# A change to a kernel

A Trainium2 kernel in raw Bass. Each change is traced through the code before it is run; then its result is given, and at the end why.

## The inputs

From the reference program:

~~~python
kernel_name = 'mk_gnn_preln_d4_gnn_r8_9b9afd'
~~~

The reference program's inputs, by name, type and shape:

~~~text
x: float32 [1250, 512]
src: int32 [20000]
dst: int32 [20000]
L0_gnn_W_l: float32 [512, 512]
L0_gnn_b_l: float32 [512]
L0_gnn_W_r: float32 [512, 512]
L0_gnn_gamma: float32 [512]
L0_gnn_beta: float32 [512]
L1_gnn_norm1_g: float32 [512]
L1_gnn_norm1_b: float32 [512]
L1_gnn_norm2_g: float32 [512]
L1_gnn_norm2_b: float32 [512]
L1_gnn_W_conv: float32 [512, 512]
L1_gnn_b_conv: float32 [512]
L1_gnn_Wq: float32 [512, 512]
L1_gnn_Wk: float32 [512, 512]
L1_gnn_Wv: float32 [512, 512]
L1_gnn_Wo: float32 [512, 512]
L1_gnn_proj: float32 [256, 64]
L2_gnn_Ws: float32 [8, 512, 64]
L2_gnn_Wb: float32 [8, 64]
L2_gnn_a_w: float32 [8, 128]
L2_gnn_a_b: float32 [8]
L3_gnn_W: float32 [512, 1536]
~~~

## The kernel

This version passes the check below. Parts that the changes do not touch are left out, as marked.

~~~python
from contextlib import ExitStack
import concourse.bass as bass
from concourse import mybir
ALU = mybir.AluOpType
ACT = mybir.ActivationFunctionType
AX = mybir.AxisListType.X
F32, BF16, F16 = mybir.dt.float32, mybir.dt.bfloat16, mybir.dt.float16
I32, I16 = mybir.dt.int32, mybir.dt.int16
RMAX = bass.bass_isa.ReduceOp.max
N, E, D = 1250, 20000, 512
TILES, ROWS = 10, 125
KD = D // 128
CHUNK = 125
PAIRS = E // (2 * CHUNK)
H, DH = 8, 64
VA = DH + 1
NPERF, MPERF = 256, 256
PB = NPERF // 128
EPS, KEPS = 1e-5, 1e-6
NEG = -1e30
CAP = 1e30
LEAD = 3
MAX_STEPS3 = ((), (), (0,), (1, 2), (3,), (4, 5), (6,), (7,), (8, 9), ())
HS = 2048.0
EXACT16 = 2048.0
TINY = 1e-30
HEAD_HALF = 5
SIZE = {F32: 4, I32: 4, BF16: 2, F16: 2, I16: 2}
def wide_matmul(pe, ps, rows, lhsT, rhs, start, stop):
    for lo, hi in ((0, 512), (512, 1024), (1024, N)):
        mm = pe.matmul(ps[0:rows, lo:hi], lhsT, rhs[:, lo:hi], start=start, stop=stop, skip_group_check=True)
    return mm
def block_at(ps, rows, t):
    at = 512 * (t // 4) + ROWS * (t % 4)
    return ps[0:rows, at:at + ROWS]
def blocks_out(copy, dst, ps, rows):
    banks = ps[0:rows, :].rearrange("p (b c) -> p b c", b=3)
    copy(dst[:, 0:1000].rearrange("p (b c) -> p b c", b=2), banks[:, 0:2, 0:500])
    return copy(dst[:, 1000:N], banks[:, 2, 0:250])
def gnn_program(nc, a, out, layers=4):
    ctx = ExitStack()
    with ctx:
        def sb(name, shape, dt=F32):
            return ctx.enter_context(nc.sbuf_tensor(name, shape, dt))
        def sem(name):
            return ctx.enter_context(nc.semaphore(name))
        x_nm = sb("x_nm", [128, TILES, D])
# ... lines 48 to 63 left out
        bl_c, ga0_c, be0_c, g1_c, b1_c, g2_c, b2_c, bc_c = [vec[:, i, :] for i in range(8)]
        bns = sb("bns", [128, KD, 3, 6])
        bnv = sb("bnv", [128, KD, 2])
        scl = sb("scl", [128, KD])
        shf = sb("shf", [128, KD])
# ... lines 69 to 94 left out
        AW = 31584
        arena = sb("arena", [128, AW])
        def region(off, shape, dt=F32):
            n = 1
            for s in shape:
                n *= s
            words = (n * SIZE[dt] + 3) // 4
            assert off + words <= AW, (off, words)
            v = arena[:, off:off + words]
            if dt != F32:
                v = v.bitcast(dt)
            if len(shape) == 2:
                v = v.rearrange("p (a b) -> p a b", a=shape[0])
            if len(shape) == 3:
                v = v.rearrange("p (a b c) -> p a b c", a=shape[0], b=shape[1])
            return v
        h_nm = region(0, [TILES, D])
        hT = region(5120, [KD, N])
        rdeg_b = region(10120, [N])
        pos_b = region(11370, [N])
        h_pair = [region(2560 * i, [TILES, D], F16) for i in range(2)]
        h32 = [region(12620 + 512 * i, [D]) for i in range(2)]
        G = 13644
        hot_src = region(10120, [2, 2, N], BF16)
        hot_dst = region(G, [2, 2, 128], BF16)
        cnt_f = [region(G + 1400 + 1250 * i, [N]) for i in range(2)]
        iota_h = region(G + 3900, [N], F16)
        e_raw = region(G + 4530, [2, 2 * CHUNK], I32)
        e_f = region(G + 5030, [2, 2 * CHUNK])
        e_col = region(G + 5530, [2, PAIRS, 2])
        pair_mm = region(G + 5900, [2])
        pair_row = arena[0:1, G + 6000:G + 6160]
        tile_lo = arena[0:1, G + 6160:G + 6170]
        up_row = arena[0:1, G + 6200:G + 6280]
        down_row = arena[0:1, G + 6280:G + 6360]
        flag = [arena[0:1, G + 6400 + 800 * i:G + 7200 + 800 * i].rearrange("p (t q) -> p t q", t=TILES)
                for i in range(2)]
        bnd = arena[0:1, G + 8000:G + 8080].rearrange("p (r t) -> p r t", r=8)
        aggT = region(G, [KD, N])
        yT = region(G + 5000, [KD, N])
# ... lines 135 to 138 left out
        oT = region(G + 16500, [KD, NPERF])
# ... lines 140 to 171 left out
        psW = [ctx.enter_context(nc.psum_tensor(f"wide{i}", [128, 1536], F32)) for i in range(2)]
        small = ctx.enter_context(nc.psum_tensor("small", [128, 1024], F32))
        psS = [small[:, 0:512], small[:, 512:1024]]
        def acc_view(ps):
            return ps[0:ROWS, 0:1024].rearrange("p (u c) -> p u c", u=2)[:, :, 0:HEAD_HALF * VA].rearrange(
                "p u (t d) -> p u t d", d=VA)
# ... lines 178 to 188 left out
        S = {n: sem(n) for n in names}
        block = ctx.enter_context(nc.Block())
        class Order:
            def __init__(self, eng, semaphore):
                self.eng, self.sem, self.base, self.n = eng, semaphore, 0, 0
            def __call__(self, ins):
                self.n += 1
                ins.then_inc(self.sem, 1)
                self.eng.wait_ge(self.sem, self.base + self.n)
        def phase_end(eng, n):
            eng.drain().then_inc(S["phase_done"], 1)
            eng.wait_ge(S["phase_done"], 5 * n)
        def s0_use(h, t):
            return TILES // 2 + (TILES + 1) * h + t + 2
        def s1_use(h, t):
            return TILES * h - TILES // 2 + t + 1
        def split_cols(eng, done, dst, rest, src):
            part = [dst[:, i, :] if len(dst.shape) == 3 else dst[:, :, i, :] for i in range(3)]
            done(eng.tensor_copy(part[0], src))
            done(eng.tensor_tensor(rest, src, part[0], ALU.subtract))
            done(eng.tensor_copy(part[1], rest))
            return eng.tensor_tensor(part[2], rest, part[1], ALU.subtract)
        def h_tiles(l):
            return TILES * min(l, 2) + KD * max(l - 2, 0)
        def has_big_count(eng):
            return eng.value_load(bounds_i[0:1, 3 * TILES:3 * TILES + 1], min_val=0, max_val=1)
        @block.sync
        def _(sp):
            col = "(k p) -> p k"
            sp.dma_start(e_raw[0:PAIRS, 0, :], a["dst"].rearrange("(p e) -> p e", p=PAIRS)).then_inc(S["edges_in"], 16)
            sp.dma_start(e_raw[0:PAIRS, 1, :], a["src"].rearrange("(p e) -> p e", p=PAIRS)).then_inc(S["edges_in"], 16)
            rows = "(k p) n -> p k n"
            sp.dma_start(w_nat[0], a["L0_gnn_W_l"].rearrange(rows, p=128)).then_inc(S["w_in"], 16)
            sp.dma_start(w_nat[1], a["L0_gnn_W_r"].rearrange(rows, p=128)).then_inc(S["w_in"], 16)
            for t in range(0, TILES, 5):
                sp.dma_start(x_nm[0:ROWS, t:t + 5, :], a["x"].rearrange("(t p) f -> p t f", p=ROWS)[:, t:t + 5, :]).then_inc(S["x_in"], 16)
            with nc.allow_non_contiguous_dma(reason="feature vectors as columns, 4 bytes a partition"):
                for i, name in enumerate(["L0_gnn_b_l", "L0_gnn_gamma", "L0_gnn_beta", "L1_gnn_norm1_g",
# ... lines 227 to 252 left out
            def stack(b, g):
                own = slice(DH * b, DH * b + DH)
                for dst, (top, low) in ((q12, (q_part[0], q_part[1])), (k11, (k_part[0], k_part[0])), (k22, (k_part[1], k_part[1])),
                                        (q13, (q_part[0], q_part[2])), (k31, (k_part[2], k_part[0]))):
                    sp.dma_start(dst[b][0:DH, :], top[own, g, :]).then_inc(S[f"stack{b}_set"], 16)
                    sp.dma_start(dst[b][DH:128, :], low[own, g, :]).then_inc(S[f"stack{b}_set"], 16)
            if layers >= 4:
                stack(0, 0)
# ... lines 261 to 265 left out
            phase_end(sp, 8)
            sp.dma_start(out.rearrange("(t p) f -> p t f", p=ROWS), x_nm[0:ROWS, :, :]).then_inc(S["stored"], 16)
            sp.wait_ge(S["stored"], 16)
        @block.gpsimd
        def _(pool):
# ... lines 271 to 278 left out
            done(pool.memset(zero_bf[:, :], 0.0))
            pool.iota(iota_h[:, :], pattern=[[1, N]], base=0, **many).then_inc(S["consts_set"], 1)
            pool.memset(half_c[:, :], 0.5)
            done(pool.memset(sel[:, :, :], 0.0))
            for r in range(3):
                done(pool.affine_select(out=sel[:, :, :], in_=sel[:, :, :], compare_op=ALU.not_equal, fill=1.0, base=-r * TILES,
                                        pattern=[[-1, TILES], [0, 128]], channel_multiplier=1))
            pool.wait_ge(S["ident_set"], 1)
            pool.tensor_copy(ident_bf[:, :], ident[:, :]).then_inc(S["sel_set"], 1)
            for t in range(TILES):
                pool.wait_ge(S["counts_f32"], t + 1)
                pool.tensor_copy(cnt[0:ROWS, t, :], cnt_f[t % 2][0:ROWS, :]).then_inc(S["counts_i16"], 1)
            phase_end(pool, 1)
            for t in range(TILES):
                pool.wait_ge(S["h_made"], t + 1)
                pool.tensor_tensor(x_nm[0:ROWS, t, :], x_nm[0:ROWS, t, :], h32[t % 2][0:ROWS, :], ALU.add).then_inc(S["x_plus_h"], 1)
            phase_end(pool, 2)
            pool.wait_ge(S["uk_max"], H)
            pool.partition_all_reduce(kmaxa[:, :], kmax[:, :], 128, RMAX).then_inc(S["kmax_all"], 1)
            phase_end(pool, 3)
            phase_end(pool, 4)
            pool.memset(v_aug[0:ROWS, :, :, DH], 1.0)
            for t in range(TILES):
                pool.wait_ge(S["wx_out"], t + 1)
                if t >= 1:
                    pool.wait_ge(S["ab_cols"], t)
                for r in range(2):
                    m = pool.tensor_tensor(a_mul[0:ROWS, r, :, :], v_aug[0:ROWS, t, :, 0:DH],
                                           a_rows[0:ROWS, :, DH * r:DH * r + DH], ALU.mult)
                m.then_inc(S["wx_mul"], 1)
            phase_end(pool, 5)
            def target_terms(h):
                pool.wait_ge(S["maxed"], TILES * (h + 1))
                z, z02 = zcol[0:ROWS, 0, :], zcol[0:ROWS, 1, :]
                done(pool.tensor_tensor(z, mcol[0:ROWS, h % 2, :], tcol[0:ROWS, h, :], ALU.add))
                done(pool.tensor_scalar(z02, z, 0.2, None, ALU.mult))
                done(pool.tensor_scalar(z, z, 0.0, 0.8, ALU.max, ALU.mult))
                done(pool.tensor_tensor(z, z, z02, ALU.add))
                pool.tensor_tensor(ucol[0:ROWS, 0, :], tcol[0:ROWS, h, :], z, ALU.subtract)
                done(pool.tensor_tensor(ucol[0:ROWS, 1, :], t02[0:ROWS, h, :], z, ALU.subtract))
                split_cols(pool, done, parts[0:ROWS, :, :, :], split_rest[0:ROWS, 0:2, :], ucol[0:ROWS, :, :]).then_inc(S["uw_cols"], 1)
# ... lines 320 to 327 left out
            def maxima_split(h):
                pool.wait_ge(S["m_made"], h + 1)
                done(pool.tensor_scalar(zcol[0:ROWS, 0, :], mcol[0:ROWS, 0, :], -1.0, None, ALU.mult))
                split_cols(pool, done, parts[0:ROWS, 0, :, :], split_rest[0:ROWS, 0, :], zcol[0:ROWS, 0, :]).then_inc(S["m_split"], 1)
# ... lines 332 to 336 left out
        def _(act):
            def copy(dst, src, **k):
                return act.activation(dst, src, ACT.Copy, **k)
            for n in range(2 * KD):
# ... lines 341 to 350 left out
                if t < TILES:
                    act.wait_ge(S["tile_counted"], t + 1)
                    if t >= 2:
                        act.wait_ge(S["counts_i16"], t - 1)
                        act.wait_ge(S["counts_turning"], 3 * (t - 1))
                    copy(cnt_f[t % 2][0:ROWS, :], psW[t % 2][0:ROWS, 0:N], accum_out=deg_col[0:ROWS, t:t + 1]).then_inc(S["counts_f32"], 1)
            act.wait_ge(S["deg_turned"], 1)
            copy(row_sb[:, 0, :], psS[1][0:3 * TILES, 0:ROWS]).then_inc(S["deg_row_out"], 1)
            roots = [0]
            def take_root(rows, cols):
                roots[0] += 1
                act.wait_ge(S["var_ready"], roots[0])
                act.activation(root[0:rows, 0:cols], var_eps[0:rows, 0:cols], ACT.Sqrt).then_inc(S["root_out"], 1)
            def upper_part(l, t):
                act.wait_ge(S["h_made"], TILES * l + t + 1)
                act.mul(h_pair[0][0:ROWS, t, :], h32[t % 2][0:ROWS, :], HS).then_inc(S["h1_made"], 1)
            def relu_norm(l):
                take_root(ROWS, TILES)
                act.wait_ge(S["ln_ready"], l + 1)
                for t in range(TILES):
                    if l < 2 and t >= 2:
                        act.wait_ge(S["h_turned"], h_tiles(l) + t - 1)
                        act.wait_ge(S["h_split"], TILES * l + t - 1)
                        if l == 0:
                            act.wait_ge(S["x_plus_h"], t - 1)
                    dst = h32[t % 2][0:ROWS, :] if l < 2 else h_nm[0:ROWS, t, :]
                    act.activation(dst, x_nm[0:ROWS, t, :], ACT.Relu, bias=nbias[0:ROWS, t:t + 1],
                                   scale=rstd[0:ROWS, t:t + 1]).then_inc(S["h_made"], 1)
                    if l < 2 and t >= 1:
                        upper_part(l, t - 1)
                if l < 2:
                    upper_part(l, TILES - 1)
            def widen(l, big):
                for half in range(2):
                    for j in range(TILES):
                        n = TILES * (2 * l + half) + j
                        if j >= 2:
                            act.wait_ge(S["cT_used"], n - 1)
                        elif n >= TILES:
                            act.wait_ge(S["agg_full"], 2 * l + half)
                        copy(cntT_16[j % 2][0:ROWS, :], cntT[0:ROWS, j, :]).then_inc(S["cT_wide"], 1)
                    with act.If(big > 0):
                        for j in range(TILES):
                            n = TILES * (2 * l + half) + j
                            if j >= 2:
                                act.wait_ge(S["lo_used"], n - 1)
                            else:
                                act.wait_ge(S["cT_used"], TILES * (2 * l + half) + TILES - 1 + j)
                            copy(cntT_16[j % 2][0:ROWS, :], cntT[0:ROWS, j, :]).then_inc(S["lo_wide"], 1)
            phase_end(act, 1)
            big = has_big_count(act)
            relu_norm(0)
            widen(0, big)
            act.wait_ge(S["vec_in"], 16 * 10)
            for f in range(KD):
                act.wait_ge(S["y_full"], f + 1)
                act.activation(yT[:, f, :], psW[f % 2][:, 0:N], ACT.Identity, bias=bl_c[:, f:f + 1]).then_inc(S["y_out"], 1)
            take_root(128, KD)
            act.wait_ge(S["y_stats"], 1)
            for f in range(KD):
                act.activation(yT[:, f, :], yT[:, f, :], ACT.Relu, bias=shf[:, f:f + 1], scale=scl[:, f:f + 1]).then_inc(S["y_scaled"], 1)
            phase_end(act, 2)
            if layers >= 2:
                relu_norm(1)
                take_root(128, KD)
                for r in range(2):
                    act.wait_ge(S["qk_full"], r + 1)
                    act.mul(qkT[:, r, :], psW[r][:, 0:KD * NPERF], DH ** -0.25).then_inc(S["qk_out"], 1)
                act.wait_ge(S["proj_turned"], 1)
                copy(projT[:, :], psW[1][:, 1024:1024 + MPERF]).then_inc(S["proj_out"], 1)
# ... lines 421 to 433 left out
                for h in range(H):
                    act.wait_ge(S["qf_turned"], h + 1)
                    copy(qfT[:, h, :], psS[h % 2][:, :]).then_inc(S["qfT_out"], 1)
                act.wait_ge(S["at_turned"], 1)
                copy(attnT.rearrange("p k n -> p (k n)"), psW[0][:, 0:KD * NPERF]).then_inc(S["atT_out"], 1)
                act.wait_ge(S["o_full"], 1)
                copy(oT.rearrange("p k n -> p (k n)"), psW[1][:, 0:KD * NPERF]).then_inc(S["o_out"], 1)
                phase_end(act, 3)
                widen(1, big)
                for f in range(KD):
                    act.wait_ge(S["conv_full"], f + 1)
                    act.activation(yT[:, f, :], psW[f % 2][:, 0:N], ACT.Relu, bias=bc_c[:, f:f + 1]).then_inc(S["conv_out"], 1)
                take_root(128, KD)
                act.wait_ge(S["y_stats"], 2)
                for f in range(KD):
                    act.activation(yT[:, f, :], yT[:, f, :], ACT.Identity, bias=shf[:, f:f + 1], scale=scl[:, f:f + 1]).then_inc(S["y_scaled"], 1)
            else:
                phase_end(act, 3)
            phase_end(act, 4)
            if layers >= 3:
                relu_norm(2)
                phase_end(act, 5)
                def b_row_in(h):
                    act.wait_ge(S["b_turned"], h + 1)
                    copy(row_sb[:, 0, :], psS[1][0:3 * TILES, 0:ROWS]).then_inc(S["b_rows"], 1)
                def b_out(h, b):
                    act.wait_ge(S["b_wide"], h + 1)
                    blocks_out(copy, b_row[b][0:ROWS, :], psW[0], ROWS).then_inc(S["b_out"], 1)
                def uw_row_in(h):
                    act.wait_ge(S["uw_turned"], h + 1)
                    copy(row_sb[:, :, :].rearrange("p r c -> p (r c)"), psS[1][0:3 * TILES, 0:2 * ROWS]).then_inc(S["uw_rows"], 1)
                def uw_out(h, b, r):
                    act.wait_ge(S["uw_wide"], 2 * h + r + 1)
                    blocks_out(copy, (u_row, w_row)[r][b][0:ROWS, :], psW[0], ROWS).then_inc(S["uw_out"], 1)
# ... lines 468 to 497 left out
            if layers >= 4:
                relu_norm(3)
                for n in range(2 * KD):
                    part, scale = ((k_part, 1.0), (q_part, DH ** -0.5))[n // KD]
                    act.wait_ge(S["proj3_full"], n + 1)
                    act.mul(part[0][:, n % KD, :], psW[n % 2][:, 0:N], scale).then_inc(S["proj3_1"], 1)
                    act.wait_ge(S["proj3_rest"], n + 1)
                    copy(part[1][:, n % KD, :], psW[n % 2][:, 0:N]).then_inc(S["proj3_2"], 1)
                phase_end(act, 7)
                def head(h):
                    act.wait_ge(S["s0_full"], s0_use(h, -1))
                    copy(row_sb[:, 0, :], psW[0][0:3 * TILES, 0:ROWS]).then_inc(S["s0_free"], 1)
                    for t in range(TILES):
                        act.wait_ge(S["s0_full"], s0_use(h, t))
                        act.wait_ge(S["prob_made"], H * TILES + h * TILES + t - 1)
                        act.activation(ex3[t % 2][0:ROWS, :], psW[0][0:ROWS, 0:N], ACT.Exp).then_inc(S["s0_free"], 1)
# ... lines 514 to 519 left out
        def _(dve):
            done = Order(dve, S["dve_done"])
            tt, ts, stt = dve.tensor_tensor, dve.tensor_scalar, dve.scalar_tensor_tensor
            def take_wait():
                dve.sem_inc(S["waits_taken"], 1)
            def x_stats(t):
                return dve.bn_stats(bn6[0:ROWS, t, :], x_nm[0:ROWS, t, :])
            dve.wait_ge(S["edges_in"], 32)
# ... lines 528 to 567 left out
            for t in range(TILES):
# ... lines 569 to 575 left out
                with dve.Fori(start, end) as n:
                    k = nc.s_assert_within(n - start + first, 0, PAIRS - 1,
                                           skip_runtime_bounds_check_because="first + (end - start) <= PAIRS by construction")
                    for g in range(2):
                        dve.wait_ge(S[f"hot{g}_free"], n + 1)
                        ts(hot_src[0:ROWS, n % 2, g, :], iota_h[0:ROWS, :], e_col[0:ROWS, 1, k, g:g + 1], None, ALU.is_equal)
                        ts(hot_dst[0:ROWS, n % 2, g, 0:ROWS], iota_h[0:ROWS, t * ROWS:(t + 1) * ROWS],
                           e_col[0:ROWS, 0, k, g:g + 1], None, ALU.is_equal).then_inc(S[f"hot{g}_made"], 1)
            roots = [0]
            def rsqrt(dst, var):
                rows, cols = dst.shape
                ts(var_eps[0:rows, 0:cols], var, EPS, None, ALU.add).then_inc(S["var_ready"], 1)
                roots[0] += 1
                dve.wait_ge(S["root_out"], roots[0])
                done(dve.reciprocal(dst, root[0:rows, 0:cols]))
            def ln_stats(l):
                for t in range(0 if l else TILES - 1, TILES):
                    s = x_stats(t)
                done(s)
                for t in range(TILES):
                    s = dve.bn_aggr(mv[0:ROWS, t, :], bn6[0:ROWS, t, :])
                done(s)
                rsqrt(rstd[0:ROWS, :], mv[0:ROWS, :, 1])
                stt(nbias[0:ROWS, :], mv[0:ROWS, :, 0], -1.0, rstd[0:ROWS, :], ALU.mult, ALU.mult).then_inc(S["ln_ready"], 1)
                if l < 2:
                    for t in range(TILES):
                        dve.wait_ge(S["h_turned"], h_tiles(l) + t + 1)
                        dve.tensor_copy(hT[:, :, t * ROWS:(t + 1) * ROWS], psS[t % 2][:, 0:KD * ROWS].rearrange("p (k c) -> p k c", k=KD)).then_inc(S["hT_made"], 1)
                        dve.wait_ge(S["h1_made"], TILES * l + t + 1)
                        stt(h_pair[1][0:ROWS, t, :], h32[t % 2][0:ROWS, :], HS, h_pair[0][0:ROWS, t, :], ALU.mult, ALU.subtract).then_inc(S["h_split"], 1)
                    return
                for k in range(KD):
                    dve.wait_ge(S["h_turned"], h_tiles(l) + k + 1)
                    blocks_out(dve.tensor_copy, hT[:, k, :], psW[k % 2], 128).then_inc(S["hT_made"], 1)
            def low_counts(l, half, big):
                with dve.If(big > 0):
                    for j in range(TILES):
                        dve.wait_ge(S["lo_wide"], TILES * (2 * l + half) + j + 1)
                        tt(cntT_16[j % 2][0:ROWS, :], cntT[0:ROWS, j, :], cntT_16[j % 2][0:ROWS, :], ALU.subtract).then_inc(S["lo_made"], 1)
            def bn_over_nodes(src, ready, gamma, beta, s_out, b_out):
                for f in range(KD):
                    ready(f)
                    for c, (lo, hi) in enumerate(((0, 512), (512, 1024), (1024, N))):
                        s = dve.bn_stats(bns[:, f, c, :], src[:, f, lo:hi])
                done(s)
                for f in range(KD):
                    s = dve.bn_aggr(bnv[:, f, :], bns[:, f, :, :].rearrange("p c s -> p (c s)"))
                done(s)
                rsqrt(s_out[:, :], bnv[:, :, 1])
                done(tt(s_out[:, :], s_out[:, :], gamma, ALU.mult))
                done(tt(b_out[:, :], bnv[:, :, 0], s_out[:, :], ALU.mult))
                return tt(b_out[:, :], beta, b_out[:, :], ALU.subtract)
            def add_back(base):
                for t in range(TILES):
                    dve.wait_ge(S["z_turned"], base + t + 1)
                    tt(x_nm[0:ROWS, t, :], x_nm[0:ROWS, t, :], psS[t % 2][0:ROWS, :], ALU.add).then_inc(S["x_updated"], 1)
            def sums(h, b, layer, ps):
                dve.wait_ge(S["prob_used"], (layer * H + h + 1) * TILES)
                acc = acc_view(ps)
                rd = rden[0:ROWS, b, :]
                rd2 = rd.rearrange("p (u t) -> p u t", u=2)
                done(ts(rd2, acc[:, :, :, DH], TINY, None, ALU.max))
                done(dve.reciprocal(rd, rd))
                done(tt(head_sum[0:ROWS, :, :, :], acc[:, :, :, 0:DH], rd2.unsqueeze(3).to_broadcast([ROWS, 2, HEAD_HALF, DH]), ALU.mult))
                xs = x_nm[0:ROWS, :, :].rearrange("p t (h d) -> p t h d", h=H)[:, :, h, :]
                tt(xs, xs, head_sum[0:ROWS, :, :, :].rearrange("p u t d -> p (u t) d"), ALU.add).then_inc(S["acc_read"], 1)
            dve.wait_ge(S["counts_f32"], TILES)
            split_cols(dve, done, parts[0:ROWS, 0, :, :], split_rest[0:ROWS, 0, :], deg_col[0:ROWS, :]).then_inc(S["deg_split"], 1)
            dve.wait_ge(S["deg_wide"], 1)
            done(blocks_out(dve.tensor_copy, pos_b, psW[0], 128))
            done(dve.tensor_reduce(bnd[:, 0, 0:1], pos_b[0:1, :], AX, ALU.max))
            done(ts(bnd[:, 0, 0:1], bnd[:, 0, 0:1], EXACT16, None, ALU.is_gt))
            done(dve.tensor_copy(bounds_i[:, 3 * TILES:3 * TILES + 1], bnd[:, 0, 0:1]))
            phase_end(dve, 1)
# ... lines 650 to 655 left out
            for k in range(KD):
                if k % 2 == 0:
                    low_counts(0, k // 2, big)
                    dve.wait_ge(S["agg_full"], k // 2 + 1)
                tt(aggT[:, k, :], psW[k % 2][:, 0:N], rdeg_b, ALU.mult).then_inc(S["agg_read"], 1)
            dve.wait_ge(S["vec_in"], 16 * 10)
            bn_over_nodes(yT, lambda f: dve.wait_ge(S["y_out"], f + 1), ga0_c, be0_c, scl, shf).then_inc(S["y_stats"], 1)
            dve.wait_ge(S["x_plus_h"], TILES)
            add_back(0)
            phase_end(dve, 2)
            if layers >= 2:
                ln_stats(1)
                bn_over_nodes(hT, lambda f: dve.wait_ge(S["hT_made"], h_tiles(2)), g1_c, b1_c, scl1, shf1).then_inc(S["bn1_ready"], 1)
                done(dve.memset(v_perf[:, :, :, DH:VA], 1.0))
                dve.wait_ge(S["v_full"], 1)
# ... lines 671 to 673 left out
                dve.wait_ge(S["qk_out"], 2)
                tt(sq, qkT, qkT, ALU.mult).then_inc(S["sq_made"], 1)
                dve.wait_ge(S["diag_full"], 1)
                for par in range(2):
# ... lines 678 to 685 left out
                stt(kbias[:, :, :], kdiag[:, :, :], -1.0, kmaxa[:, :].unsqueeze(2).to_broadcast([128, H, PB]),
                    ALU.mult, ALU.subtract).then_inc(S["kbias_set"], 1)
                for h in range(H):
                    dve.wait_ge(S["kf_exp"], h + 1)
                    ts(kf[:, h, :], kf[:, h, :], MPERF ** -0.5, KEPS, ALU.mult, ALU.add).then_inc(S["kf_made"], 1)
                for h in range(H):
                    dve.wait_ge(S["uq_full"], h + 1)
                    done(dve.tensor_reduce(qmax[:, h, :], psW[h % 2][:, 0:PB * MPERF].rearrange("p (b m) -> p b m", b=PB), AX, ALU.max))
                    stt(qbias[:, h, :], qdiag[:, h, :], -1.0, qmax[:, h, :], ALU.mult, ALU.subtract).then_inc(S["uq_max"], 1)
                for h in range(H):
                    dve.wait_ge(S["qf_exp"], h + 1)
                    ts(qf[:, h, :], qf[:, h, :], MPERF ** -0.5, KEPS, ALU.mult, ALU.add).then_inc(S["qf_made"], 1)
                for h in range(H):
                    dve.wait_ge(S["kv_full"], h + 1)
                    dve.tensor_copy(kv_perf[:, h, :, :], psW[h % 2][:, 0:PB * VA].rearrange("p (b d) -> p b d", b=PB)).then_inc(S["kv_out"], 1)
                for h in range(H):
                    dve.wait_ge(S["at_full"], h + 1)
                    at = psW[h % 2][:, 512:512 + PB * VA].rearrange("p (b d) -> p b d", b=PB)
                    done(ts(pz[:, h, :], at[:, :, DH], KEPS, None, ALU.add))
                    done(dve.reciprocal(pz[:, h, :], pz[:, h, :]))
                    tt(attn[:, :, h * DH:(h + 1) * DH], at[:, :, 0:DH], pz[:, h, :].unsqueeze(2).to_broadcast([128, PB, DH]),
                       ALU.mult).then_inc(S["at_out"], 1)
                phase_end(dve, 3)
                for k in range(KD):
                    if k % 2 == 0:
                        low_counts(1, k // 2, big)
                        dve.wait_ge(S["agg_full"], 2 + k // 2 + 1)
                    done(stt(aggT[:, k, :], psW[k % 2][:, 0:N], scl1[:, k:k + 1], rdeg_b, ALU.mult, ALU.mult))
                    stt(aggT[:, k, :], pos_b, shf1[:, k:k + 1], aggT[:, k, :], ALU.mult, ALU.add).then_inc(S["agg_read"], 1)
                for f in range(KD):
                    dve.wait_ge(S["conv_out"], f + 1)
                    done(tt(yT[:, f, :], yT[:, f, :], hT[:, f, :], ALU.add))
                    tt(yT[:, f, 0:NPERF], yT[:, f, 0:NPERF], oT[:, f, :], ALU.add)
                    done(ts(yT[:, f, NPERF:N], yT[:, f, NPERF:N], oT[:, f, NPERF - 1:NPERF], None, ALU.add))
                bn_over_nodes(yT, lambda f: None, g2_c, b2_c, scl, shf).then_inc(S["y_stats"], 1)
                add_back(TILES)
            else:
                phase_end(dve, 3)
            phase_end(dve, 4)
            if layers >= 3:
                ln_stats(2)
                dve.wait_ge(S["w_in"], 16 * (7 + KD + 3))
                for t in range(TILES):
                    dve.wait_ge(S["wx_full"], t + 1)
                    tt(v_aug[0:ROWS, t, :, 0:DH], psS[t % 2][0:ROWS, :].rearrange("p (h d) -> p h d", h=H),
                       wb_row[0:ROWS, :].rearrange("p (h d) -> p h d", h=H), ALU.add).then_inc(S["wx_out"], 1)
                    dve.wait_ge(S["wx_mul"], t + 1)
                    dve.tensor_reduce(tcol[0:ROWS, :, t], a_mul[0:ROWS, 0, :, :], AX, ALU.add)
                    dve.tensor_reduce(bcol[0:ROWS, :, t], a_mul[0:ROWS, 1, :, :], AX, ALU.add).then_inc(S["ab_cols"], 1)
                dve.wait_ge(S["ab_cols"], TILES)
                split_cols(dve, done, b_parts[0:ROWS, :, :, :], split_rest[0:ROWS, :, :], bcol[0:ROWS, :, :]).then_inc(S["b_parts_set"], 1)
# ... lines 737 to 742 left out
                def largest(h, b, k):
                    if not (isinstance(h, int) and h == 0 and k < 2):
                        dve.wait_ge(S["maxed"], h * TILES + k - 1)
                    take_wait()
                    dve.tensor_tensor_reduce(junk[0:ROWS, k % 2, :], b_row[b][0:ROWS, :], mask[0:ROWS, k, :], 1.0, 2 * NEG,
                                             ALU.add, ALU.max, mcol[0:ROWS, b, k:k + 1]).then_inc(S["maxed"], 1)
                def make_prob(n, k, ordered=True):
                    dve.wait_ge(S["ex_made"], n + 1)
                    if ordered:
                        dve.wait_ge(S["prob_used"], n - 1)
                    stt(prob[k % 2][0:ROWS, :], ex2[k % 2][0:ROWS, :], CAP, cntT[0:ROWS, k, :],
                        ALU.min, ALU.mult).then_inc(S["prob_made"], 1)
                def head(h, b):
                    first, last, before = (isinstance(h, int) and h == k for k in (0, H - 1, H - 2))
                    dve.wait_ge(S["uw_out"], 2 * h + 2)
                    for t in range(TILES):
                        n = h * TILES + t
                        stt(score[(b * TILES + t) % 4][0:ROWS, :], u_row[b][0:ROWS, :], b08[0:ROWS, h, t:t + 1], w_row[b][0:ROWS, :],
                            ALU.add, ALU.max).then_inc(S["score_made"], 1)
                        if t < TILES - LEAD and not last:
                            largest(h + 1, 1 - b, t + LEAD)
# ... lines 764 to 771 left out
                SUM_STEPS = 3
# ... lines 773 to 794 left out
            if layers >= 4:
                ln_stats(3)
                for n in range(2 * KD):
                    part, scale = ((k_part, 1.0), (q_part, DH ** -0.5))[n // KD]
                    ps = psW[n % 2][:, 0:N]
                    dve.wait_ge(S["proj3_1"], n + 1)
                    stt(ps, ps, scale, part[0][:, n % KD, :], ALU.mult, ALU.subtract).then_inc(S["proj3_rest"], 1)
                    dve.wait_ge(S["proj3_2"], n + 1)
                    tt(part[2][:, n % KD, :], ps, part[1][:, n % KD, :], ALU.subtract).then_inc(S["proj3_out"], 1)
                for t in range(TILES):
                    dve.wait_ge(S["v3_full"], t + 1)
                    dve.tensor_copy(v_aug[0:ROWS, t, :, 0:DH], psS[t % 2][0:ROWS, :].rearrange("p (h d) -> p h d", h=H)).then_inc(S["v3_out"], 1)
                done(ts(mask3[0:ROWS, :, :], cntT[0:ROWS, :, :], 0.0, NEG, ALU.is_equal, ALU.mult))
                phase_end(dve, 7)
                def maximum(t, i, use):
                    dve.wait_ge(S[f"s{i}_full"], use)
                    take_wait()
                    return dve.tensor_tensor_reduce(psW[i][0:ROWS, 0:N], psW[i][0:ROWS, 0:N], mask3[0:ROWS, t, :], 1.0, 2 * NEG,
                                                    ALU.add, ALU.max, mcol[0:ROWS, 0, t:t + 1])
                def head3(h, more, last):
                    for t in range(TILES):
# ... lines 816 to 824 left out
                        dve.wait_ge(S["prob_used"], n - 1)
                        stt(prob3[t % 2][0:ROWS, :], ex3[t % 2][0:ROWS, :], CAP, cnt[0:ROWS, t, :], ALU.min, ALU.mult).then_inc(S["prob_made"], 1)
                        for k in steps[1:2]:
                            maximum(k, 1, s1_use(h + 1, k)).then_inc(S["s1_free"], 1)
# ... lines 829 to 844 left out
        def _(pe):
            def turn(dst, src, k):
                return pe.transpose(dst, src, ident[0:k, 0:k])
            def turn_parts(ps, src):
                return pe.matmul(ps[0:3 * TILES, 0:ROWS], src.rearrange("p r t -> p (r t)"), ident_bf[0:ROWS, 0:ROWS], start=True, stop=True)
# ... lines 850 to 872 left out
            def turn_counts(t):
                pe.wait_ge(S["counts_f32"], t + 1)
                for r, (lo, hi) in enumerate(((0, 4), (4, 8), (8, 10))):
                    n = 3 * t + r
                    if n >= 2:
                        pe.wait_ge(S["counts_turn_read"], n - 1)
                    if n == 2:
                        pe.wait_ge(S["edge_cols"], 1)
                    for j in range(lo, hi):
                        m = turn(psS[n % 2][0:ROWS, (j - lo) * ROWS:(j - lo + 1) * ROWS], cnt_f[t % 2][0:ROWS, j * ROWS:(j + 1) * ROWS], ROWS)
                    m.then_inc(S["counts_turning"], 1)
            def zero_matmul(ps, start, stop):
                for lo, hi in ((0, 512), (512, 1024), (1024, N)):
                    mm = pe.matmul(ps[0:ROWS, lo:hi], zero_bf[:, 0:ROWS], zero_bf[:, 0:hi - lo], start=start, stop=stop)
                return mm
# ... lines 888 to 905 left out
            pe.wait_ge(S["deg_split"], 1)
            turn_parts(psS[1], parts[0:ROWS, 0, :, :]).then_inc(S["deg_turned"], 1)
            pe.wait_ge(S["deg_row_out"], 1)
            def spread(ps, row, signal):
                for t in range(TILES):
                    m = pe.matmul(block_at(ps, 128, t), sel[:, t, :], row, start=True, stop=True)
                m.then_inc(signal, 1)
            spread(psW[0], row_sb[:, 0, :], S["deg_wide"])
            phase_end(pe, 1)
            def turn_h(l):
                if l < 2:
                    for t in range(TILES):
                        pe.wait_ge(S["h_made"], TILES * l + t + 1)
                        if t >= 2:
                            pe.wait_ge(S["hT_made"], h_tiles(l) + t - 1)
                        for k in range(KD):
                            m = turn(psS[t % 2][:, k * ROWS:(k + 1) * ROWS], h32[t % 2][0:ROWS, 128 * k:128 * k + 128], ROWS)
                        m.then_inc(S["h_turned"], 1)
                    return
                for k in range(KD):
                    if k >= 2:
                        pe.wait_ge(S["hT_made"], h_tiles(l) + k - 1)
                    for t in range(TILES):
                        if k == 0:
                            pe.wait_ge(S["h_made"], TILES * l + t + 1)
                        m = turn(block_at(psW[k % 2], 128, t), h_nm[0:ROWS, t, 128 * k:128 * k + 128], ROWS)
                    m.then_inc(S["h_turned"], 1)
            def zero_all(ps, start, stop):
                for lo, hi in ((0, 512), (512, 1024), (1024, N)):
                    mm = pe.matmul(ps[:, lo:hi], zero_bf[:, 0:128], zero_bf[:, 0:hi - lo], start=start, stop=stop, skip_group_check=True)
                return mm
            def aggregate(l, big):
                def tile(half, j, start):
                    for kk in range(2):
                        k = 2 * half + kk
                        if start and half == 1:
                            pe.wait_ge(S["agg_read"], l * KD + kk + 1)
                        for part in h_pair:
                            m = wide_matmul(pe, psW[kk], 128, part[0:ROWS, j, 128 * k:128 * k + 128], cntT_16[j % 2][0:ROWS, :],
                                            start and part is h_pair[0], False)
                    return m
                pe.wait_ge(S["h_split"], TILES * (l + 1))
                for half in range(2):
                    first = TILES * (2 * l + half)
# ... lines 950 to 958 left out
                    m.then_inc(S["agg_full"], 1)
            def turn_back(base):
                for t in range(TILES):
                    if t >= 2:
                        pe.wait_ge(S["x_updated"], base + t - 1)
                    for k in range(KD):
                        m = turn(psS[t % 2][0:ROWS, 128 * k:128 * k + 128], yT[:, k, t * ROWS:(t + 1) * ROWS], 128)
                    m.then_inc(S["z_turned"], 1)
# ... lines 967 to 969 left out
            for f in range(KD):
                pe.wait_ge(*((S["y_out"], f - 1) if f >= 2 else (S["agg_read"], KD - 1 + f)))
                for k in range(2 * KD):
                    w, r = ((w_b, hT), (w_a, aggT))[k // KD]
                    if f == 0 and k == KD:
                        pe.wait_ge(S["agg_read"], KD)
                    m = wide_matmul(pe, psW[f % 2], 128, w[:, k % KD, 128 * f:128 * f + 128], r[:, k % KD, :], k == 0, k == 2 * KD - 1)
                m.then_inc(S["y_full"], 1)
# ... lines 978 to 980 left out
            if layers >= 2:
                turn_h(1)
                pe.wait_ge(S["w_in"], 16 * 6)
                pe.wait_ge(S["hT_made"], h_tiles(2))
                for r, w in enumerate((w_a, w_b)):
                    for f in range(KD):
# ... lines 987 to 1009 left out
                def features(r, h):
                    p = slice(DH * (h % 2), DH * (h % 2) + DH)
                    for b in range(PB):
                        at = NPERF * (h // 2) + 128 * b
                        m = pe.matmul(psW[h % 2][:, MPERF * b:MPERF * b + MPERF], qkT[p, r, at:at + 128], projT[p, :], start=True, stop=True)
                    return m
# ... lines 1016 to 1019 left out
                for h in range(H):
                    pe.wait_ge(*((S["uk_max"], H) if h < 2 else (S["kf_exp"], h - 1)))
                    features(1, h).then_inc(S["uk2_full"], 1)
                for h in range(H):
                    pe.wait_ge(*((S["kf_exp"], H) if h < 2 else (S["qf_exp"], h - 1)))
                    features(0, h).then_inc(S["uq_full"], 1)
                pe.wait_ge(S["kf_made"], H)
# ... lines 1027 to 1056 left out
                for k in range(KD):
                    for b in range(PB):
                        m = turn(psW[0][:, NPERF * k + 128 * b:NPERF * k + 128 * b + 128], attn[:, b, 128 * k:128 * k + 128], 128)
                m.then_inc(S["at_turned"], 1)
                pe.wait_ge(S["atT_out"], 1)
                for f in range(KD):
                    for k in range(KD):
                        m = pe.matmul(psW[1][:, NPERF * f:NPERF * f + NPERF], wo[:, k, 128 * f:128 * f + 128], attnT[:, k, :],
                                      start=(k == 0), stop=(k == KD - 1))
                m.then_inc(S["o_full"], 1)
                phase_end(pe, 3)
                aggregate(1, big)
                pe.wait_ge(S["w_in"], 16 * 7)
                for f in range(KD):
                    if f >= 2:
                        pe.wait_ge(S["conv_out"], f - 1)
                    if f == 0:
                        pe.wait_ge(S["agg_read"], 2 * KD)
                    for k in range(KD):
                        m = wide_matmul(pe, psW[f % 2], 128, w_a[:, k, 128 * f:128 * f + 128], aggT[:, k, :], k == 0, k == KD - 1)
                    m.then_inc(S["conv_full"], 1)
                pe.wait_ge(S["y_scaled"], 2 * KD)
                turn_back(TILES)
            else:
                phase_end(pe, 3)
            phase_end(pe, 4)
            if layers >= 3:
                turn_h(2)
                pe.wait_ge(S["hT_made"], h_tiles(3))
                pe.wait_ge(S["w_in"], 16 * (7 + KD + 3))
                for t in range(TILES):
                    if t >= 2:
                        pe.wait_ge(S["wx_out"], t - 1)
                    for k in range(KD):
                        m = pe.matmul(psS[t % 2][0:ROWS, :], hT[:, k, t * ROWS:(t + 1) * ROWS],
                                      w_gat[:, k, :, :].rearrange("p h d -> p (h d)"), start=(k == 0), stop=(k == KD - 1))
                    m.then_inc(S["wx_full"], 1)
                phase_end(pe, 5)
                def b_turn(h):
                    turn_parts(psS[1], b_parts[0:ROWS, h, :, :]).then_inc(S["b_turned"], 1)
                def b_spread(h):
                    pe.wait_ge(S["b_rows"], h + 1)
                    if not isinstance(h, int) or h >= 2:
                        pe.wait_ge(S["uw_out"], 2 * h - 2)
                    elif h == 1:
                        pe.wait_ge(S["b_out"], 1)
                    spread(psW[0], row_sb[:, 0, :], S["b_wide"])
                def uw_turn(h):
                    pe.wait_ge(S["uw_cols"], h + 1)
                    for r in range(2):
                        m = turn_parts(psS[1][:, r * ROWS:(r + 1) * ROWS], parts[0:ROWS, r, :, :])
                    m.then_inc(S["uw_turned"], 1)
                def uw_spread(h, r):
                    if r == 0:
                        pe.wait_ge(S["uw_rows"], h + 1)
                        if not isinstance(h, int) or h < H - 1:
                            pe.wait_ge(S["b_out"], h + 2)
                    else:
                        pe.wait_ge(S["uw_out"], 2 * h + 1)
                    spread(psW[0], row_sb[:, r, :], S["uw_wide"])
                def weigh(h, layer, t, ps, prob):
                    pe.wait_ge(S["prob_made"], (layer * H + h) * TILES + t + 1)
                    if t == 0:
                        pe.wait_ge(S["acc_read"], layer * H + h)
                    acc = acc_view(ps)
                    for i in range(TILES):
                        m = pe.matmul(acc[:, i // HEAD_HALF, i % HEAD_HALF, :], prob[t % 2][0:ROWS, i * ROWS:(i + 1) * ROWS],
                                      v_aug[0:ROWS, t, h, :], start=(t == 0 and i % HEAD_HALF == 0), stop=(t == TILES - 1),
                                      skip_group_check=True)
                    m.then_inc(S["prob_used"], 1)
# ... lines 1127 to 1159 left out
            if layers >= 4:
                turn_h(3)
                pe.wait_ge(S["hT_made"], h_tiles(4))
                pe.wait_ge(S["w_in"], 16 * (7 + KD + 6))
                for n in range(2 * KD):
# ... lines 1165 to 1181 left out
                def score_for_max(b, t, i, use):
                    pe.wait_ge(S[f"s{i}_free"], use)
                    own = slice(t * ROWS, (t + 1) * ROWS)
                    wide_matmul(pe, psW[i], ROWS, q12[b][:, own], k11[b], True, False)
                    wide_matmul(pe, psW[i], ROWS, q12[b][:, own], k22[b], False, True).then_inc(S[f"s{i}_full"], 1)
                def maxima_row(h):
                    pe.wait_ge(S["m_split"], h + 1)
                    pe.wait_ge(S["s0_free"], s0_use(h, -1))
                    turn_parts(psW[0], parts[0:ROWS, 0, :, :]).then_inc(S["s0_full"], 1)
# ... lines 1191 to 1228 left out
INS = ["x", "src", "dst", "L0_gnn_W_l", "L0_gnn_b_l", "L0_gnn_W_r", "L0_gnn_gamma", "L0_gnn_beta", "L1_gnn_norm1_g",
       "L1_gnn_norm1_b", "L1_gnn_norm2_g", "L1_gnn_norm2_b", "L1_gnn_W_conv", "L1_gnn_b_conv", "L1_gnn_Wq", "L1_gnn_Wk",
       "L1_gnn_Wv", "L1_gnn_Wo", "L1_gnn_proj", "L2_gnn_Ws", "L2_gnn_Wb", "L2_gnn_a_w", "L2_gnn_a_b", "L3_gnn_W"]
def kernel(**inputs):
# ... lines 1233 to 1237 left out
    for name in INS:
        arr = np.ascontiguousarray(inputs[name])
        arrays[f"in_{name}"] = arr
        aps[name] = nc.dram_tensor(f"in_{name}", arr.shape, mybir.dt.from_np(arr.dtype), kind="ExternalInput").ap()
    out = nc.dram_tensor("out", (N, D), F32, kind="ExternalOutput").ap()
# ... lines 1243 to 1246 left out
~~~

## The check

Each version is built for the chip and then run in the instruction-level simulator with its race detector on. The run must end, and the outputs must be finite and agree with the reference within bounds. A version can fail by a data race, a semaphore race, a deadlock, NaN or inf, wrong values, a read of memory that it has not written, or a refusal by the build. The simulator fills memory that was never written with NaN and refuses most reads of bytes that still belong to an earlier tile.

## Change 1, to the kernel above

~~~diff
--- before.py
+++ after.py
@@ -23,6 +23,7 @@
 MAX_STEPS3 = ((), (), (0,), (1, 2), (3,), (4, 5), (6,), (7,), (8, 9), ())
 HS = 2048.0
 EXACT16 = 2048.0
+RING = 4
 TINY = 1e-30
 HEAD_HALF = 5
 SIZE = {F32: 4, I32: 4, BF16: 2, F16: 2, I16: 2}
@@ -113,8 +114,8 @@
         rdeg_b = region(10120, [N])
         pos_b = region(11370, [N])
         h_pair = [region(2560 * i, [TILES, D], F16) for i in range(2)]
-        h32 = [region(12620 + 512 * i, [D]) for i in range(2)]
         G = 13644
+        h32 = [region(G + 5000 + 512 * i, [D]) for i in range(RING)]
         hot_src = region(10120, [2, 2, N], BF16)
         hot_dst = region(G, [2, 2, 128], BF16)
         cnt_f = [region(G + 1400 + 1250 * i, [N]) for i in range(2)]
@@ -291,7 +292,7 @@
             phase_end(pool, 1)
             for t in range(TILES):
                 pool.wait_ge(S["h_made"], t + 1)
-                pool.tensor_tensor(x_nm[0:ROWS, t, :], x_nm[0:ROWS, t, :], h32[t % 2][0:ROWS, :], ALU.add).then_inc(S["x_plus_h"], 1)
+                pool.tensor_tensor(x_nm[0:ROWS, t, :], x_nm[0:ROWS, t, :], h32[t % RING][0:ROWS, :], ALU.add).then_inc(S["x_plus_h"], 1)
             phase_end(pool, 2)
             pool.wait_ge(S["uk_max"], H)
             pool.partition_all_reduce(kmaxa[:, :], kmax[:, :], 128, RMAX).then_inc(S["kmax_all"], 1)
@@ -363,17 +364,17 @@
                 act.activation(root[0:rows, 0:cols], var_eps[0:rows, 0:cols], ACT.Sqrt).then_inc(S["root_out"], 1)
             def upper_part(l, t):
                 act.wait_ge(S["h_made"], TILES * l + t + 1)
-                act.mul(h_pair[0][0:ROWS, t, :], h32[t % 2][0:ROWS, :], HS).then_inc(S["h1_made"], 1)
+                act.mul(h_pair[0][0:ROWS, t, :], h32[t % RING][0:ROWS, :], HS).then_inc(S["h1_made"], 1)
             def relu_norm(l):
                 take_root(ROWS, TILES)
                 act.wait_ge(S["ln_ready"], l + 1)
                 for t in range(TILES):
-                    if l < 2 and t >= 2:
-                        act.wait_ge(S["h_turned"], h_tiles(l) + t - 1)
-                        act.wait_ge(S["h_split"], TILES * l + t - 1)
+                    if l < 2 and t >= RING:
+                        act.wait_ge(S["h_turned"], h_tiles(l) + t - RING + 1)
+                        act.wait_ge(S["h_split"], TILES * l + t - RING + 1)
                         if l == 0:
-                            act.wait_ge(S["x_plus_h"], t - 1)
-                    dst = h32[t % 2][0:ROWS, :] if l < 2 else h_nm[0:ROWS, t, :]
+                            act.wait_ge(S["x_plus_h"], t - RING + 1)
+                    dst = h32[t % RING][0:ROWS, :] if l < 2 else h_nm[0:ROWS, t, :]
                     act.activation(dst, x_nm[0:ROWS, t, :], ACT.Relu, bias=nbias[0:ROWS, t:t + 1],
                                    scale=rstd[0:ROWS, t:t + 1]).then_inc(S["h_made"], 1)
                     if l < 2 and t >= 1:
@@ -402,6 +403,7 @@
             relu_norm(0)
             widen(0, big)
             act.wait_ge(S["vec_in"], 16 * 10)
+            act.wait_ge(S["x_plus_h"], TILES)
             for f in range(KD):
                 act.wait_ge(S["y_full"], f + 1)
                 act.activation(yT[:, f, :], psW[f % 2][:, 0:N], ACT.Identity, bias=bl_c[:, f:f + 1]).then_inc(S["y_out"], 1)
@@ -589,7 +591,7 @@
                 dve.wait_ge(S["root_out"], roots[0])
                 done(dve.reciprocal(dst, root[0:rows, 0:cols]))
             def ln_stats(l):
-                for t in range(0 if l else TILES - 1, TILES):
+                for t in range(0 if l == 3 else TILES - 1, TILES):
                     s = x_stats(t)
                 done(s)
                 for t in range(TILES):
@@ -602,7 +604,7 @@
                         dve.wait_ge(S["h_turned"], h_tiles(l) + t + 1)
                         dve.tensor_copy(hT[:, :, t * ROWS:(t + 1) * ROWS], psS[t % 2][:, 0:KD * ROWS].rearrange("p (k c) -> p k c", k=KD)).then_inc(S["hT_made"], 1)
                         dve.wait_ge(S["h1_made"], TILES * l + t + 1)
-                        stt(h_pair[1][0:ROWS, t, :], h32[t % 2][0:ROWS, :], HS, h_pair[0][0:ROWS, t, :], ALU.mult, ALU.subtract).then_inc(S["h_split"], 1)
+                        stt(h_pair[1][0:ROWS, t, :], h32[t % RING][0:ROWS, :], HS, h_pair[0][0:ROWS, t, :], ALU.mult, ALU.subtract).then_inc(S["h_split"], 1)
                     return
                 for k in range(KD):
                     dve.wait_ge(S["h_turned"], h_tiles(l) + k + 1)
@@ -629,6 +631,10 @@
                 for t in range(TILES):
                     dve.wait_ge(S["z_turned"], base + t + 1)
                     tt(x_nm[0:ROWS, t, :], x_nm[0:ROWS, t, :], psS[t % 2][0:ROWS, :], ALU.add).then_inc(S["x_updated"], 1)
+                    if t >= 1:
+                        dve.wait_ge(S["x_updated"], base + t)
+                        x_stats(t - 1)
+                dve.wait_ge(S["x_updated"], base + TILES)
             def sums(h, b, layer, ps):
                 dve.wait_ge(S["prob_used"], (layer * H + h + 1) * TILES)
                 acc = acc_view(ps)
@@ -713,11 +719,12 @@
                     done(stt(aggT[:, k, :], psW[k % 2][:, 0:N], scl1[:, k:k + 1], rdeg_b, ALU.mult, ALU.mult))
                     stt(aggT[:, k, :], pos_b, shf1[:, k:k + 1], aggT[:, k, :], ALU.mult, ALU.add).then_inc(S["agg_read"], 1)
                 for f in range(KD):
+                    tt(hT[:, f, 0:NPERF], hT[:, f, 0:NPERF], oT[:, f, :], ALU.add)
+                    done(ts(hT[:, f, NPERF:N], hT[:, f, NPERF:N], oT[:, f, NPERF - 1:NPERF], None, ALU.add))
+                def add_conv(f):
                     dve.wait_ge(S["conv_out"], f + 1)
                     done(tt(yT[:, f, :], yT[:, f, :], hT[:, f, :], ALU.add))
-                    tt(yT[:, f, 0:NPERF], yT[:, f, 0:NPERF], oT[:, f, :], ALU.add)
-                    done(ts(yT[:, f, NPERF:N], yT[:, f, NPERF:N], oT[:, f, NPERF - 1:NPERF], None, ALU.add))
-                bn_over_nodes(yT, lambda f: None, g2_c, b2_c, scl, shf).then_inc(S["y_stats"], 1)
+                bn_over_nodes(yT, add_conv, g2_c, b2_c, scl, shf).then_inc(S["y_stats"], 1)
                 add_back(TILES)
             else:
                 phase_end(dve, 3)
@@ -919,7 +926,7 @@
                         if t >= 2:
                             pe.wait_ge(S["hT_made"], h_tiles(l) + t - 1)
                         for k in range(KD):
-                            m = turn(psS[t % 2][:, k * ROWS:(k + 1) * ROWS], h32[t % 2][0:ROWS, 128 * k:128 * k + 128], ROWS)
+                            m = turn(psS[t % 2][:, k * ROWS:(k + 1) * ROWS], h32[t % RING][0:ROWS, 128 * k:128 * k + 128], ROWS)
                         m.then_inc(S["h_turned"], 1)
                     return
                 for k in range(KD):
@@ -1071,8 +1078,10 @@
                     if f >= 2:
                         pe.wait_ge(S["conv_out"], f - 1)
                     if f == 0:
-                        pe.wait_ge(S["agg_read"], 2 * KD)
+                        pe.wait_ge(S["agg_read"], 2 * KD - 1)
                     for k in range(KD):
+                        if f == 0 and k == KD - 1:
+                            pe.wait_ge(S["agg_read"], 2 * KD)
                         m = wide_matmul(pe, psW[f % 2], 128, w_a[:, k, 128 * f:128 * f + 128], aggT[:, k, :], k == 0, k == KD - 1)
                     m.then_inc(S["conv_full"], 1)
                 pe.wait_ge(S["y_scaled"], 2 * KD)
~~~

### Trace

1. The diff, in order.
 - `RING = 4` is added.
 - `h32` goes from two slots at 12620 to four at `G + 5000 + 512 * i`.
 - Pool's x+h add, ACT's `upper_part` and `relu_norm`, DVE's `h_split` op and PE's `turn_h` index `t % RING`; three waits use `t - RING + 1`.
 - ACT gains a wait on `x_plus_h` for TILES before writing `yT`.
 - `ln_stats` runs all statistics only for `l == 3`; `add_back` now computes `x_stats(t - 1)` and waits on `x_updated`.
 - Layer 1 adds `oT` into `hT` first, and `add_conv(f)` becomes the `ready` callback.
 - PE's conv wait on `agg_read` splits into 2*KD-1 and 2*KD.

2. Placement of `h32`. With G = 13644 the slots cover words G+5000 to G+7048, i.e. 18644 to 20692, under AW = 31584. Printed neighbours there: `e_raw` (last 30 words), `e_f`, `e_col`, `pair_mm`, `pair_row`, `tile_lo`, `up_row`, `down_row`, part of `flag`, and `yT` blocks 0 and 1. `aggT` ends at G+5000 exactly. The edge buffers serve the counting, which precedes `phase_end(..., 1)`: each engine drains, then waits for `phase_done` 5. The first `h32` write is in `relu_norm(0)`, after that barrier. `cnt_f` and `iota_h` end below G+4530.

3. Can ACT's `yT` write in layer 0 destroy an `h32` slot still being read? `yT[:, 0, :]` covers G+5000..6250, slots 0, 1 and part of 2; tiles 8 and 9 use slots 0 and 1.
 - The write waits for `y_full` 1. PE signals that after `aggregate`, whose line is `pe.wait_ge(S["h_split"], TILES * (l + 1))`, so DVE has read every slot.
 - Each DVE split waited on `h_turned` and `h1_made`, which covers PE's transposes and ACT's own reads.
 - Pool is the fourth reader, and its reads of tiles 6 to 9 have no link to `y_full`. The added `act.wait_ge(S["x_plus_h"], TILES)` covers it. Pool needs only `h_made`, so no cycle arises.

4. Ring waits. For t = 0..3 there is no wait. At t = 4 slot 0 is reused: `h_turned` >= h_tiles+1, `h_split` >= 10l+1, `x_plus_h` >= 1, each meaning tile 0 is done. At t = 6 the counts are 3, for tile 2 in slot 2. At t = 9 they are 6, for tile 5 in slot 1. ACT's own read of tile t-4 is covered because its `h1_made` precedes the `h_split` awaited. With h_tiles(1) = 10 layer 1 counts agree. PE stays held to two PSUM halves by `hT_made`, and DVE needs only `h_turned` and `h1_made`, which for tile t need nothing of ACT beyond tile t+1. No cycle forms.

5. Layer 1 reuse. `relu_norm(1)` follows `phase_end(act, 2)`, and `turn_back(0)` reads `yT` before it. Do later phase-3 buffers share these words? Their placements are left out (lines 135 to 171). For ACT's products such as `qkT`, the write follows `take_root(128, KD)`, whose `var_ready` DVE issues only after the last `h_split` and the later `done` waits on the in-order Vector queue; the transposes were awaited through `h_turned`. A weight DMA into those words during `relu_norm(1)`, or `cntT_16` placed there, cannot be decided from the printed lines. Layer 1 `yT` is written after `phase_end(act, 3)`.

6. Statistics. For l = 1 and l = 2, `ln_stats` now runs only `x_stats(9)`. Who writes `bn6` for 0..8?
 - `add_back(0)` at t = 1: tile 1's add is issued, then `x_updated` >= 1 means tile 0 is stored, then `x_stats(0)`. At t = 5 it waits for 5 and takes tile 4. At t = 9 it waits for 9 and takes tile 8. The closing wait for 10 covers tile 9 before `x_stats(9)`.
 - With base 10 the values are 11 to 20, matching twenty increments by DVE alone.
 - Does `x_nm` change between? `x_plus_h` is complete before `add_back(0)`, and only `add_back(TILES)` writes it in layer 1. Layer 2's `sums` changes it, and l = 3 recomputes all ten. For l = 0 the start remains TILES-1.
 - `bn6` was last read by `bn_aggr` calls closed by `done`, and a phase barrier lies between the new writes and their readers.

7. `hT` update. Is `hT` still needed unmodified? The q, k, v products and the batch statistics read it before phase 3 ends; conv reads `w_a` and `aggT`, aggregation reads `h_pair`. The next writer is `ln_stats(2)`, after phase 4. `oT` is finished before phase 3 ends. For each f, columns 0:256 get `oT[:, f, :]` and 256:1250 get column 255, as before; relu(conv) + (h + o) differs from the old order only in rounding. The `tt` without `done` precedes a `ts` with one on the strict FIFO Vector queue, and the later `done` waits separate it from `add_conv`'s read by intervening ops. The Trainium skill's VectorE page says a same-engine read-after-write needs the semaphore or one intervening op; both are present even for f = 3, where the `ts` intervenes.

8. `add_conv(f)` waits `conv_out` f+1, adds, and `done` closes before `bn_stats` reads `yT[:, f, lo:hi]`. ACT rewrites `yT` only after `y_stats` 2. The callback receives f once per block, before three chunks of 512, 512 and 226. `scl` and `shf` were last read before phase 2 ended.

9. Conv wait. Layer 0 leaves `agg_read` at 4. Value 7 means `aggT[0..2]` are ready and `psW[0]` (k = 2) has been read, so f = 0 may overwrite `psW[0]`. DVE may still read `psW[1]` for k = 3; these are different banks (three per tensor). At k = 3 PE waits for 8 before reading `aggT[3]`, and f = 1, writing `psW[1]`, comes later. DVE's `agg_read` 8 depends on `agg_full` 4 only, already signalled. An open accumulation group across that wait is undisturbed.

10. Weighing. No printed line yields a fault. The riskiest new access is ACT's write of `yT` over `h32` slots Pool may be reading, closed by the added `x_plus_h` wait. The remaining doubt is a hidden arena buffer overlapping G+5000..G+7048 while the ring is live. The forecast is a pass.

Verdict before the run: it passes the check (chance of passing: 80 in 100).

### Result

The version passed the check.

## Why change 1 passed

A near version failed with a data race:

~~~text
RaceCondition: Single-core race (core 0)
WRITE(arena) without proper synchronization with prior op READ(arena) which is Pool instruction #37, but this WRITE is only synchronized with Pool instructions through #34.
Prior Instruction I-304 :  PL TensorTensor wait:S[h_made]>=9 out=[dt.float32@x_nm_set+4096:[[5120, 125], [1, 512]]] in=[dt.float32@x_nm_set+4096:[[5120, 125], [1, 512]], dt.float32@arena_set+18644:[[31584, 125], [1, 512]]] op=AluOpType.add  update:S[x_plus_h]++1
[cut]
~~~

From that version to this one:

~~~diff
--- before.py
+++ after.py
@@ -404,4 +404,5 @@
             widen(0, big)
             act.wait_ge(S["vec_in"], 16 * 10)
+            act.wait_ge(S["x_plus_h"], TILES)
             for f in range(KD):
                 act.wait_ge(S["y_full"], f + 1)
~~~

The easiest place to break was the new home of `h32`. Slot 0 starts at word G+5000 = 18644, exactly where `yT` starts. In the kernel before the change `h32` began at word 12620 and ended at 13644, outside `yT`, so no wait was needed between Pool's reads and ACT's first `yT` write.

`yT[:, 0, :]` now covers slots 0 and 1 and part of slot 2. `y_full` implies `h_split`, hence that DVE, PE and ACT have read the ring. It implies nothing about Pool's reads of tiles 6 to 9. Inside `relu_norm(0)` the last wait on Pool is at t = 9, `x_plus_h` >= 9 - 4 + 1 = 6, which covers tiles 0 to 5 only.

The near version lacks `act.wait_ge(S["x_plus_h"], TILES)`. Its message names Pool #37, waiting `h_made` >= 9, which is tile 8 reading `arena_set+18644`, slot 0. The write was synchronized through #34, three Pool instructions earlier, which is tile 5 as counted. The writing instruction is cut from the message; the `yT` write for f = 0 is the likely one.

The deciding rule comes from the code and the message: a write needs a semaphore path from every other engine that reads those bytes. The added wait for 10 supplies Pool's. Pool waits only for `h_made` there, so it adds no cycle.

The trace in hindsight. The forecast was right. Step 3 decided it: it found Pool to be the fourth reader, its reads of tiles 6 to 9 without a link to `y_full`, and named the added wait. The near version's message names Pool's read of slot 0, and the one added wait, just before ACT's `yT` writes, removes the race. The ring counts recompute: 1 at t = 4, 3 at t = 6, 6 at t = 9; so do the 7 and 8 of `agg_read`.

Step 5 left open whether an unseen arena buffer overlaps words 18644 to 20692 while the ring is live, because lines 135 to 138 and 140 to 171 are left out. The pass settles that for the simulator's run only; on a chip it is not run.

To carry over. When a buffer moves into memory that a later array reuses, list every engine that reads the buffer and find a wait from each one before the later array's first write. A ring's own reuse waits leave the last tiles, up to the ring's depth, uncovered.
